# A change to a kernel

A Trainium2 kernel in Tile for eight cores. Each change is traced through the code before it is run; then its result is given, and at the end why.

## The inputs

From the reference program:

~~~python
kernel_name = 'mk_prb_d1_jaxref_r4_2d08ed'
~~~

The reference program's inputs, by name, type and shape, before any split over the cores:

~~~text
L0_attn_x: bfloat16 [4, 1024, 256]
L0_attn_conv_w: bfloat16 [256, 1, 4]
L0_attn_conv_b: bfloat16 [256]
L0_attn_Wd: bfloat16 [256, 256]
L0_attn_bd: bfloat16 [256]
L0_attn_Wb: bfloat16 [16, 256]
L0_attn_Wc: bfloat16 [16, 256]
L0_attn_log_a: bfloat16 [256, 16]
L0_attn_Wg: bfloat16 [256, 256]
L0_attn_bg: bfloat16 [256]
L0_attn_Wo: bfloat16 [256, 256]
L0_attn_bo: bfloat16 [256]
L0_ffn_kernel: bfloat16 [256, 256]
L0_ffn_bias: bfloat16 [256]
L0_ffn_a: bfloat16 [256, 16]
L0_ffn_b: bfloat16 [16, 256]
~~~

## The kernel

This version passes the check below. Lines that stand in the diff are not repeated here, as marked.

~~~python
import numpy as np
import ml_dtypes
from concourse import bass, mybir
from concourse.libnrt import (
    PhysicalAddress,
    get_dma_mask_from_physical,
    logical_to_physical_core_id,
)
F32 = mybir.dt.float32
BF16 = mybir.dt.bfloat16
ACT = mybir.ActivationFunctionType
ALU = mybir.AluOpType
AX = mybir.AxisListType
P = 128
# ... lines 15 to 30 stand in the diff
        "L0_attn_bd": ("hbm",),
        "L0_attn_log_a": ("hbm", None),
        "L0_attn_Wg": ("hbm", None),
        "L0_attn_bg": ("hbm",),
    }
def _mask(src_phys, dst_phys, count, taken):
    free = get_dma_mask_from_physical(src_phys, dst_phys) & ~taken
    mine = [e for e in range(16) if free >> e & 1][:count]
    assert len(mine) == count
    return sum(1 << e for e in mine)
def _arm_info(arm):
    slot = arm.node_id_4
    lg = arm.logical
    chip = lg - lg % 8
    phys = [logical_to_physical_core_id(chip + r, slot, trn_type="TRN2") for r in range(8)]
    return lg % 8, phys
def _send(nc, cc, arm, targets, sem, src_of, dst_of, count=None):
    me, phys = _arm_info(arm)
    taken = 0
    transfers = []
    per = count or 16 // len(targets(me))
    order = sorted(targets(me), key=lambda r: get_dma_mask_from_physical(phys[me], phys[r]).bit_count())
    for r in order:
        m = _mask(phys[me], phys[r], per, taken)
        taken |= m
        pa = PhysicalAddress.from_phys(phys[r], node_id=arm.node_id_4)
        transfers.append(
            bass.RemoteDMATransfer(
                dma_engine_mask=m,
                srcs=[src_of(me, r)],
                dsts=[bass.Dst(dst_of(me, r), rid=pa.rid, pnc=pa.pnc, write_sem=sem.sem)],
                alu_op=bass.HOSTGEN_ALU_COPY,
            )
        )
    cc.remote_dma_fused(transfers)
def kernel(tc, ins, outs):
    import contextlib
# ... lines 68 to 81 stand in the diff
        ps_y = st.enter_context(tc.tile_pool(name="psy", bufs=2, space=bass.MemoryType.PSUM))
# ... lines 83 to 95 stand in the diff
        nc.sync.dma_start(out=xs[:, 0:2, :], in_=xv[:, 0:2, :])
        kst = ld(nc.scalar, [P, P + 248], k_d[:, :], "kst")
# ... lines 98 to 109 stand in the diff
        nc.gpsimd.dma_start(out=bdg[:, 1:2], in_=ins["L0_attn_bg"].rearrange("(p o) -> p o", o=1))
        kern = ld(nc.sync, [P, 2, D], ins["L0_ffn_kernel"].rearrange("(h p) f -> p h f", p=P), "kern")
        wg = ld(nc.sync, [P, D], ins["L0_attn_Wg"][:, :], "wg")
        wo = ld(nc.sync, [P, 2, D], ins["L0_attn_Wo"].rearrange("(h p) f -> p h f", p=P), "wo")
        fa = ld(nc.sync, [P, 2, N], ins["L0_ffn_a"].rearrange("(h p) r -> p h r", p=P), "fa")
        fb = ld(nc.sync, [N, D], ins["L0_ffn_b"][:, :], "fb")
        brow = ctile([2, 2, D], BF16, "brow")
        for k, nm in enumerate(("L0_ffn_bias", "L0_attn_bo")):
            nc.sync.dma_start(
                out=brow[k : k + 1], in_=ins[nm].rearrange("(o d) -> o d", o=1).unsqueeze(1).to_broadcast([1, 2, D])
            )
# ... lines 121 to 129 stand in the diff
        )
        epst = ctile([P, 1], F32, "epst")
        nc.vector.memset(epst[:], 1e-5)
        xnT = ctile([P, 2, T + 4], BF16, "xnT")
        nc.vector.memset(xnT[:, :, 0:4], 0.0)
        ones2 = ctile([2, P], BF16, "ones2")
# ... lines 136 to 175 stand in the diff
                esel[:, k * 1024 : (k + 1) * 1024].rearrange("p (a b) -> p a b", b=N),
                ident[:, k * 64 : (k + 1) * 64].unsqueeze(2).to_broadcast([P, 64, N]),
            )
        cb = ctile([P, 2], F32, "cb")
        nc.gpsimd.tensor_copy(cb[:], cbt[:])
# ... lines 181 to 223 stand in the diff
                nc.vector.tensor_copy(
                    wbcT[:, i, h],
# ... lines 226 to 231 stand in the diff
        crep = ctile([P, T], BF16, "crep")
        def delta(c0, c1):
            pd = pf32("pd")
            for h in range(2):
                nc.tensor.matmul(pd[:, 0 : c1 - c0], wT[:, 0, h, :], xc[:, h, c0:c1], start=(h == 0), stop=(h == 1))
            nc.scalar.activation(dt[:, c0:c1], pd[:, 0 : c1 - c0], ACT.Softplus, bias=bd[:, 0:1])
        def umul(c0, c1):
            nc.vector.tensor_tensor(
                u[:, c0:c1], dt[:, c0:c1], xc[:, bass.ds(par_v, 1), c0:c1].squeeze(1), ALU.mult
            )
        def proj(i, c0, c1, copy):
            pb = pf32("pb")
            for h in range(2):
                nc.tensor.matmul(
                    pb[:, 0 : c1 - c0], wbcT[:, i, h].rearrange("p a b -> p (a b)"), xc[:, h, c0:c1],
                    start=(h == 0), stop=(h == 1),
# ... lines 248 to 406 stand in the diff
            nc.tensor.transpose(pt[:, h * P : (h + 1) * P], wg[:, h * P : (h + 1) * P], ident)
        nc.scalar.copy(wT[:, 1].rearrange("p b c -> p (b c)"), pt[:, 0 : 2 * P])
        def gates(c):
            pg = pf32("pg")
            for h in range(2):
                nc.tensor.matmul(
# ... lines 413 to 426 stand in the diff
        def ffn_transposes():
            pt = ptile()
            for h in range(2):
                nc.tensor.transpose(pt[0:N, h * P : (h + 1) * P], fa[:, h, :], ident)
            nc.scalar.copy(faT[:].rearrange("p a b -> p (a b)"), pt[0:N, 0 : 2 * P])
            pt = ptile()
            for h in range(2):
                for e in range(2):
                    nc.tensor.transpose(
                        pt[:, h * D + e * P : h * D + (e + 1) * P], wo[:, e, h * P : (h + 1) * P], ident
                    )
            nc.scalar.activation(woT[:].rearrange("p a b -> p (a b)"), pt[:, 0 : 2 * D], ACT.Copy, scale=0.5)
        def ffn_weights():
            pl = pf32("pl")
            for h in range(2):
                nc.tensor.matmul(pl[:, h * D : (h + 1) * D], faT[:, h, :], fb[:], start=True, stop=True)
            nc.vector.tensor_tensor(
                weff[:].rearrange("p a b -> p (a b)"), pl[:], qf[:].rearrange("p a b -> p (a b)"), ALU.add
# ... lines 445 to 455 stand in the diff
                    for h in range(2):
                        nc.tensor.matmul(
                            o[:, j, :], xo[:, h, 2 * k + j, :], weff[:, h, :],
# ... lines 459 to 537 stand in the diff
~~~

## The check

Each version is built for the chip and then run in the instruction-level simulator with its race detector on. The run must end, and the outputs must be finite and agree with the reference within bounds. A version can fail by a data race, a semaphore race, a deadlock, NaN or inf, wrong values, a read of memory that it has not written, or a refusal by the build. The simulator fills memory that was never written with NaN and refuses most reads of bytes that still belong to an earlier tile. Tile gives a tile its slot at its first write; tiles of one tag take their slots in the order in which the code first writes them, while other ready work may be reordered; a deadlock over slots is found when the kernel is built. The race detector takes semaphore waits and drains, with what follows from them, as order. Queue order serves between TensorE's matmuls and transposes, except in the row-tile case below; on another engine it does not order a compute instruction's write after an earlier compute instruction's read, whatever the distance. It also counts as data races, when nothing orders them, two engines on one PSUM bank and 32-partition quadrant, reads included; two matmuls from different row tiles of one tiling mode into one bank and quadrant; and two Pool instructions in which different Q7 cores both read or both write the same 16 partitions, the cores being counted from each operand's start partition. A wait on an engine's compute instruction covers its earlier compute instructions. Most reads of SBUF or PSUM bytes last written under another tensor's name are refused, padding included.

## Change 1, to the kernel above

~~~diff
--- before.py
+++ after.py
@@ -15,16 +15,23 @@
 D = 256
 N = 16
 T = 1024
-CH = 256
-NCH = T // CH
 G = 16
-GB = 4
-TPC = CH // P
-GT = G // GB
-W = CH + 2
 MAGIC = 12582912.0
+SIZES = (256, 256, 256, 128, 128)
+OFFS = (0, 256, 512, 768, 896)
+NCH = len(SIZES)
+CA = SIZES[0]
+SEG = 1040
+BATCHES = []
+for _c, _n in enumerate(SIZES):
+    _gb = 1024 // _n
+    for _g0 in range(0, G, _gb):
+        BATCHES.append((_c, _g0, _gb))
+NI = len(BATCHES)
+LAST = [max(i for i, b in enumerate(BATCHES) if b[0] == c) for c in range(NCH)]
+NB = 8
+NRING = 12
 def input_shard_spec():
-    half = ("hbm",)
     return {
         "L0_attn_x": (("core_a", "core_b"), None, None),
         "L0_attn_Wd": ("hbm", None),
@@ -68,14 +75,14 @@
     nc = tc.nc
     x = ins["L0_attn_x"]
     out = outs[0]
-    pool_eng = mybir.EngineType.Pool
     E = mybir.EngineType
+    pool_eng = E.Pool
     k_np = np.zeros((P, P + 248), dtype=ml_dtypes.bfloat16)
     for k in range(P):
         k_np[k, k] = 1
         k_np[k, P + 120 + k // N] = 1
     k_d = nc.inline_tensor(k_np, name="k_c")
-    ud = nc.dram_tensor("u_bounce", [NCH, 8, G, CH], BF16)
+    uds = [nc.dram_tensor(f"u_bounce{c}", [8, G, SIZES[c]], BF16) for c in range(NCH)]
     with contextlib.ExitStack() as st:
         const = st.enter_context(tc.tile_pool(name="const", bufs=1))
         ps = st.enter_context(tc.tile_pool(name="ps", bufs=4, space=bass.MemoryType.PSUM))
@@ -83,13 +90,17 @@
         ps_o = st.enter_context(tc.tile_pool(name="pso", bufs=2, space=bass.MemoryType.PSUM))
         def ctile(shape, dtype, name):
             return const.tile(shape, dtype, name=name)
-        zbuf = ctile([P, NCH, 2, P], BF16, "zbuf")
-        gbuf = ctile([P, NCH, 8, D], BF16, "gbuf")
+        def ptile():
+            return ps.tile([P, 1024], BF16, name="pt", tag="ps")
+        def pf32(name):
+            return ps.tile([P, 512], F32, name=name, tag="ps")
+        zbuf = ctile([P, 2, T // 2], BF16, "zbuf")
+        gbuf = ctile([P, 4, 8, D], BF16, "gbuf")
         st.enter_context(tc.manual_schedule(engines={E.Activation, E.DVE, E.Pool, E.PE, E.SP}))
         nc.scalar.preload_act_table_set("natural_log_exp_and_others")
-        def ld(eng, shape, src, name, dst=None):
+        def ld(eng, shape, src, name):
             t = ctile(shape, BF16, name)
-            eng.dma_start(out=t[:] if dst is None else dst(t), in_=src)
+            eng.dma_start(out=t[:], in_=src)
             return t
         xs = ctile([P, T // P, D], BF16, "xs")
         xv = x[0].rearrange("(j p) d -> p j d", p=P)
@@ -98,12 +109,12 @@
         ident = kst[:, 0:P]
         cw = ld(nc.scalar, [P, 2, 4], ins["L0_attn_conv_w"].rearrange("(h p) o k -> p h (o k)", p=P), "cw")
         nc.sync.dma_start(out=xs[:, 2:5, :], in_=xv[:, 2:5, :])
+        la = ld(nc.scalar, [G, P], ins["L0_attn_log_a"].rearrange("(g e) n -> g (e n)", g=G), "la")
         nc.sync.dma_start(out=xs[:, 5:8, :], in_=xv[:, 5:8, :])
         wd = ld(nc.sync, [P, D], ins["L0_attn_Wd"][:, :], "wd")
         wbc = ctile([2 * N, D], BF16, "wbc")
         nc.sync.dma_start(out=wbc[0:N, :], in_=ins["L0_attn_Wb"][:, :])
         nc.sync.dma_start(out=wbc[N : 2 * N, :], in_=ins["L0_attn_Wc"][:, :])
-        la = ld(nc.sync, [G, P], ins["L0_attn_log_a"].rearrange("(g e) n -> g (e n)", g=G), "la")
         cbt = ld(nc.gpsimd, [P, 2], ins["L0_attn_conv_b"].rearrange("(h p) -> p h", p=P), "cbt")
         bdg = ctile([P, 2], BF16, "bdg")
         nc.gpsimd.dma_start(out=bdg[:, 0:1], in_=ins["L0_attn_bd"].rearrange("(p o) -> p o", o=1))
@@ -121,9 +132,12 @@
         par_s = nc.sync.partition_id() % 2
         par_v = nc.vector.partition_id() % 2
         par_p = nc.gpsimd.partition_id() % 2
-        xres = ctile([P, NCH, D], BF16, "xres")
-        xr4 = x[0].rearrange("(c q p) d -> q p c d", c=NCH, q=2)
-        nc.sync.dma_start(out=xres[:], in_=xr4[bass.ds(par_s, 1)].squeeze(0))
+        xres = ctile([P, 4, D], BF16, "xres")
+        xr3 = x[0, 0:768].rearrange("(c q p) d -> q p c d", c=3, q=2)
+        nc.sync.dma_start(out=xres[:, 0:3], in_=xr3[bass.ds(par_s, 1)].squeeze(0))
+        for k in range(2):
+            xr1 = x[0, 768 + 128 * k : 896 + 128 * k].rearrange("(q p) d -> q p d", q=2)
+            nc.sync.dma_start(out=xres[64 * k : 64 * k + 64, 3, :], in_=xr1[bass.ds(par_s, 1)].squeeze(0))
         nc.gpsimd.memset(gbuf[:].rearrange("p a b c -> p (a b c)").bitcast(F32), 0.0)
         cc = st.enter_context(
             tc.collective(replica_groups=[list(range(8))], shared_outs=[zbuf[:], gbuf[:]], sems=2 * NCH)
@@ -136,40 +150,67 @@
         nc.vector.memset(ones2[:], 1.0)
         ones1 = ctile([1, P], BF16, "ones1")
         nc.vector.memset(ones1[:], 1.0)
-        NB = 8
-        da_all = ctile([P, NB, GB, W], BF16, "da")
-        bt_all = ctile([P, NB, GB, W], BF16, "bt")
+        da_all = ctile([P, NRING, SEG], BF16, "da")
+        bt_all = ctile([P, NRING, SEG], BF16, "bt")
         for t in (da_all, bt_all):
-            nc.gpsimd.memset(t[:, :, :, 0:2], 0.0)
-        das = [da_all[:, k] for k in range(NB)]
-        bts = [bt_all[:, k] for k in range(NB)]
-        hts = [ctile([P, GB, W], BF16, f"ht{k}") for k in range(4)]
-        hcs = [ctile([P, GB, CH], BF16, f"hc{k}") for k in range(4)]
-        urs = [ctile([P, GB, CH], BF16, f"ur{k}") for k in range(NCH * GT)]
+            for s0, s1, n in ((0, NB, 256), (NB, NRING, 128)):
+                w = n + 2
+                nc.gpsimd.memset(
+                    t[:, s0:s1, 0 : 1024 // n * w].rearrange("p s (g t) -> p s g t", t=w)[:, :, :, 0:2], 0.0
+                )
+        def seg(t, i):
+            c, g0, gb = BATCHES[i]
+            w = SIZES[c] + 2
+            slot = i % NB if SIZES[c] == 256 else NB + (i - LAST[2] - 1)
+            return t[:, slot, 0 : gb * w].rearrange("p (g t) -> p g t", t=w)
+        ht_all = ctile([P, 4, SEG], BF16, "ht")
+        hc_all = ctile([P, 4, 1024], BF16, "hc")
+        ur_all = ctile([P, NI, 1024], BF16, "ur")
+        def hseg(i):
+            c, g0, gb = BATCHES[i]
+            w = SIZES[c] + 2
+            return ht_all[:, i % 4, 0 : gb * w].rearrange("p (g t) -> p g t", t=w)
+        def cseg(i):
+            return hc_all[:, i % 4].rearrange("p (g t) -> p g t", t=SIZES[BATCHES[i][0]])
+        def useg(i):
+            return ur_all[:, i].rearrange("p (g t) -> p g t", t=SIZES[BATCHES[i][0]])
+        def tsl(i):
+            c = BATCHES[i][0]
+            return slice(OFFS[c], OFFS[c] + SIZES[c])
         stats = ctile([P, T // P, 6], F32, "stats")
         mv = ctile([P, T // P, 2], F32, "mv")
         rstd = ctile([P, T // P], F32, "rstd")
+        nmr = ctile([P, T // P], F32, "nmr")
         xn = ctile([P, T // P, D], BF16, "xn")
         def ln_stats(j):
             nc.vector.bn_stats(stats[:, j, :], xs[:, j, :])
             nc.vector.bn_aggr(mv[:, j, :], stats[:, j, :])
-        def ln_rstd(j0, j1):
-            nc.scalar.activation(rstd[:, j0:j1], mv[:, j0:j1, 1], ACT.Ln, bias=epst[:, 0:1])
-            nc.scalar.activation(rstd[:, j0:j1], rstd[:, j0:j1], ACT.Exp, scale=-0.5)
         def ln_apply(j):
             nc.vector.tensor_scalar(
                 xn[:, j, :], xs[:, j, :], mv[:, j, 0:1], rstd[:, j : j + 1], ALU.subtract, ALU.mult
             )
-        def ptile():
-            return ps.tile([P, 1024], BF16, name="pt", tag="ps")
-        def pf32(name):
-            return ps.tile([P, 512], F32, name=name, tag="ps")
         def xn_transpose(j0, j1, h, pt, o):
             for k, j in enumerate(range(j0, j1)):
                 nc.tensor.transpose(pt[:, o + k * P : o + (k + 1) * P], xn[:, j, h * P : (h + 1) * P], ident)
         for j in (0, 1):
             ln_stats(j)
-        ln_rstd(0, 2)
+        nc.scalar.activation(rstd[:, 0:2], mv[:, 0:2, 1], ACT.Ln, bias=epst[:, 0:1])
+        nc.scalar.activation(rstd[:, 0:2], rstd[:, 0:2], ACT.Exp, scale=-0.5)
+        cwd = ctile([P, 2, 4, P], BF16, "cwd")
+        cwf = ctile([P, 2, 4], F32, "cwf")
+        nc.vector.tensor_copy(cwf[:], cw[:])
+        def diag(h):
+            for k in range(4):
+                nc.vector.tensor_scalar(cwd[:, h, k, :], ident, cwf[:, h, k : k + 1], None, ALU.mult)
+        diag(0)
+        for j in (0, 1):
+            ln_apply(j)
+        diag(1)
+        pt = ptile()
+        for h in range(2):
+            xn_transpose(0, 2, h, pt, h * CA)
+        nc.vector.tensor_copy(xnT[:, 0, 4 : 4 + CA], pt[:, 0:CA])
+        nc.scalar.copy(xnT[:, 1, 4 : 4 + CA], pt[:, CA : 2 * CA])
         esel = ctile([P, G * P], BF16, "esel")
         for k in range(2):
             nc.gpsimd.tensor_copy(
@@ -181,43 +222,28 @@
         bd = ctile([P, 2], F32, "bd")
         nc.gpsimd.tensor_copy(bd[:], bdg[:])
         nc.gpsimd.tensor_scalar(bd[:, 1:2], bd[:, 1:2], 0.5, None, ALU.mult)
-        ln_stats(2)
-        for j in (0, 1):
-            ln_apply(j)
-        pt = ptile()
-        for h in range(2):
-            xn_transpose(0, 2, h, pt, h * CH)
-        nc.scalar.copy(xnT[:, 1, 4 : 4 + CH], pt[:, CH : 2 * CH])
-        cwd = ctile([P, 2, 4, P], BF16, "cwd")
-        cwf = ctile([P, 2, 4], F32, "cwf")
-        nc.vector.tensor_copy(cwf[:], cw[:])
-        for h in range(2):
-            for k in range(4):
-                nc.vector.tensor_scalar(cwd[:, h, k, :], ident, cwf[:, h, k : k + 1], None, ALU.mult)
-        nc.vector.tensor_copy(xnT[:, 0, 4 : 4 + CH], pt[:, 0:CH])
-        xc = ctile([P, 2, T], BF16, "xc")
-        def conv(h, c0, c1, pc):
-            for k in range(4):
-                nc.tensor.matmul(
-                    pc, cwd[:, h, k, :], xnT[:, h, 1 + k + c0 : 1 + k + c1], start=(k == 0), stop=(k == 3)
-                )
-        for j in range(3, 8):
-            ln_stats(j)
-        ln_rstd(2, 8)
         wT = ctile([P, 2, 2, P], BF16, "wT")
         wbcT = ctile([P, 2, 2, 8, N], BF16, "wbcT")
         acol = ctile([P, G], F32, "acol")
         pt = ptile()
+        nc.tensor.transpose(pt[:, 320 : 320 + G], la[:], ident[0:G, 0:G])
         for h in range(2):
             nc.tensor.transpose(pt[:, h * P : (h + 1) * P], wd[:, h * P : (h + 1) * P], ident)
         for h in range(2):
             nc.tensor.transpose(pt[:, 256 + h * 32 : 288 + h * 32], wbc[:, h * P : (h + 1) * P], ident[0:32, 0:32])
-        nc.tensor.transpose(pt[:, 320 : 320 + G], la[:], ident[0:G, 0:G])
         nc.scalar.activation(acol[:], pt[:, 320 : 320 + G], ACT.Exp)
+        xc = ctile([P, 2, T], BF16, "xc")
+        def conv(h, c0, c1, pc):
+            for k in range(4):
+                nc.tensor.matmul(
+                    pc, cwd[:, h, k, :], xnT[:, h, 1 + k + c0 : 1 + k + c1], start=(k == 0), stop=(k == 3)
+                )
         for h in range(2):
             pc = pf32("pc")
-            conv(h, 0, CH, pc[:, 0:CH])
-            nc.scalar.activation(xc[:, h, 0:CH], pc[:, 0:CH], ACT.Silu, bias=cb[:, h : h + 1])
+            conv(h, 0, CA, pc[:, 0:CA])
+            nc.scalar.activation(xc[:, h, 0:CA], pc[:, 0:CA], ACT.Silu, bias=cb[:, h : h + 1])
+        for j in (2, 3):
+            ln_stats(j)
         nc.vector.tensor_copy(wT[:, 0].rearrange("p b c -> p (b c)"), pt[:, 0 : 2 * P])
         for i in range(2):
             for h in range(2):
@@ -226,6 +252,18 @@
                     pt[:, 256 + h * 32 + i * N : 256 + h * 32 + (i + 1) * N].unsqueeze(1).to_broadcast([P, 8, N]),
                 )
         nc.vector.tensor_scalar(acol[:], acol[:], -1.0, None, ALU.mult)
+        for j in range(4, 8):
+            ln_stats(j)
+        def pow_rstd(j0, j1):
+            nc.gpsimd.tensor_scalar(rstd[:, j0:j1], mv[:, j0:j1, 1], 1e-5, -0.5, ALU.add, ALU.pow)
+        pow_rstd(2, 4)
+        pow_rstd(4, 8)
+        nc.gpsimd.tensor_tensor(nmr[:, 4:8], mv[:, 4:8, 0], rstd[:, 4:8], ALU.mult)
+        nc.gpsimd.tensor_scalar(nmr[:, 4:8], nmr[:, 4:8], -1.0, None, ALU.mult)
+        for j in range(4, 8):
+            nc.gpsimd.tensor_scalar(
+                xn[:, j, :], xs[:, j, :], rstd[:, j : j + 1], nmr[:, j : j + 1], ALU.mult, ALU.add
+            )
         dt = ctile([P, T], BF16, "dt")
         u = ctile([P, T], BF16, "u")
         brep = ctile([P, T], BF16, "brep")
@@ -248,159 +286,176 @@
                 )
             copy((brep, crep)[i][:, c0:c1], pb[:, 0 : c1 - c0])
         def spread(i):
-            c, gb = divmod(i, GT)
-            for k in range(GB):
-                g = gb * GB + k
+            c, g0, gb = BATCHES[i]
+            for k in range(gb):
+                g = g0 + k
                 nc.sync.dma_start(
-                    out=urs[i][:, k, :],
-                    in_=u[8 * g : 8 * g + 8, c * CH : (c + 1) * CH].unsqueeze(1).to_broadcast([8, N, CH]),
+                    out=useg(i)[:, k, :],
+                    in_=u[8 * g : 8 * g + 8, tsl(i)].unsqueeze(1).to_broadcast([8, N, SIZES[c]]),
                 )
         def bounce(c):
+            nc.sync.dma_start(out=uds[c].rearrange("e g t -> g e t"), in_=u[:, OFFS[c] : OFFS[c] + SIZES[c]])
+        def spread2(i):
+            c, g0, gb = BATCHES[i]
             nc.sync.dma_start(
-                out=ud[c].rearrange("e g t -> g e t"), in_=u[:, c * CH : (c + 1) * CH]
-            )
-        def spread2(i):
-            c, gb = divmod(i, GT)
-            nc.sync.dma_start(
-                out=urs[i][:].rearrange("p k t -> p (k t)"),
-                in_=ud[c, :, gb * GB : (gb + 1) * GB, :]
-                .rearrange("e k t -> e (k t)").unsqueeze(1).to_broadcast([8, N, GB * CH]),
-            )
-        def gsel(g):
-            return esel[:, g * P : (g + 1) * P]
-        def replicate(src, i, k2, name):
-            c, gb = divmod(i, GT)
+                out=ur_all[:, i],
+                in_=uds[c][:, g0 : g0 + gb, :].rearrange("e k t -> e (k t)").unsqueeze(1).to_broadcast([8, N, 1024]),
+            )
+        def replicate(src, i, k0, name):
+            c, g0, gb = BATCHES[i]
+            n = SIZES[c]
             pr = pf32(name)
-            for k in range(2):
-                nc.tensor.matmul(
-                    pr[:, k * CH : (k + 1) * CH], gsel(gb * GB + 2 * k2 + k), src[:, c * CH : (c + 1) * CH],
-                    start=True, stop=True,
+            for k in range(512 // n):
+                g = g0 + k0 + k
+                nc.tensor.matmul(
+                    pr[:, k * n : (k + 1) * n], esel[:, g * P : (g + 1) * P], src[:, tsl(i)], start=True, stop=True
                 )
             return pr
         def decay(i):
-            gb = i % GT
-            da = das[i % NB]
-            for k2 in range(GB // 2):
-                pdr = replicate(dt, i, k2, "pdr")
-                for k in range(2):
-                    g = gb * GB + 2 * k2 + k
+            c, g0, gb = BATCHES[i]
+            n = SIZES[c]
+            da = seg(da_all, i)
+            for k0 in range(0, gb, 512 // n):
+                pdr = replicate(dt, i, k0, "pdr")
+                for k in range(512 // n):
+                    g = g0 + k0 + k
                     nc.scalar.activation(
-                        da[:, 2 * k2 + k, 2:W], pdr[:, k * CH : (k + 1) * CH], ACT.Exp, scale=acol[:, g : g + 1]
+                        da[:, k0 + k, 2:], pdr[:, k * n : (k + 1) * n], ACT.Exp, scale=acol[:, g : g + 1]
                     )
+        def rep_t(t, i, gb):
+            return t[:, tsl(i)].unsqueeze(1).to_broadcast([P, gb, SIZES[BATCHES[i][0]]])
         def bmul(i, eng):
-            sl = slice(i // GT * CH, (i // GT + 1) * CH)
+            eng.tensor_tensor(seg(bt_all, i)[:, :, 2:], useg(i), rep_t(brep, i, BATCHES[i][2]), ALU.mult)
+        def bmul_ps(i):
+            for k0 in (0, 2):
+                pu = replicate(u, i, k0, "pu")
+                nc.vector.tensor_tensor(
+                    seg(bt_all, i)[:, k0 : k0 + 2, 2:], pu[:].rearrange("p (k t) -> p k t", k=2), rep_t(brep, i, 2),
+                    ALU.mult,
+                )
+        def scan(i, k0=0, k1=None):
+            k1 = BATCHES[i][2] if k1 is None else k1
+            nc.vector.tensor_tensor_scan(
+                hseg(i)[:, k0:k1].rearrange("p g t -> p (g t)"), seg(da_all, i)[:, k0:k1].rearrange("p g t -> p (g t)"),
+                seg(bt_all, i)[:, k0:k1].rearrange("p g t -> p (g t)"), 0.0, ALU.mult, ALU.add,
+            )
+        def carry(i):
+            c, g0, gb = BATCHES[i]
+            if c + 1 == NCH:
+                return
+            for i2, (c2, h0, hb) in enumerate(BATCHES):
+                if c2 == c + 1 and max(g0, h0) < min(g0 + gb, h0 + hb):
+                    a, b = max(g0, h0), min(g0 + gb, h0 + hb)
+                    nc.vector.tensor_copy(
+                        seg(bt_all, i2)[:, a - h0 : b - h0, 1], hseg(i)[:, a - g0 : b - g0, SIZES[c] + 1]
+                    )
+        def cmul(i, eng, k0=0, k1=None):
+            k1 = BATCHES[i][2] if k1 is None else k1
             eng.tensor_tensor(
-                bts[i % NB][:, :, 2:W], urs[i][:], brep[:, sl].unsqueeze(1).to_broadcast([P, GB, CH]), ALU.mult
-            )
-        def bmul_ps(i):
-            sl = slice(i // GT * CH, (i // GT + 1) * CH)
-            for k2 in range(GB // 2):
-                pu = replicate(u, i, k2, "pu")
-                nc.vector.tensor_tensor(
-                    bts[i % NB][:, 2 * k2 : 2 * k2 + 2, 2:W], pu[:].rearrange("p (k t) -> p k t", k=2),
-                    brep[:, sl].unsqueeze(1).to_broadcast([P, 2, CH]), ALU.mult,
-                )
-        def scan(i):
-            nc.vector.tensor_tensor_scan(
-                hts[i % 4][:].rearrange("p g t -> p (g t)"), das[i % NB].rearrange("p g t -> p (g t)"),
-                bts[i % NB].rearrange("p g t -> p (g t)"), 0.0, ALU.mult, ALU.add,
-            )
-        def carry(i):
-            if i + GT < NCH * GT:
-                nc.vector.tensor_copy(bts[(i + GT) % NB][:, :, 1], hts[i % 4][:, :, W - 1])
-        def cmul(i, eng, k0=0, k1=GB):
-            sl = slice(i // GT * CH, (i // GT + 1) * CH)
-            eng.tensor_tensor(
-                hcs[i % 4][:, k0:k1], hts[i % 4][:, k0:k1, 2:W],
-                crep[:, sl].unsqueeze(1).to_broadcast([P, k1 - k0, CH]), ALU.mult,
+                cseg(i)[:, k0:k1], hseg(i)[:, k0:k1, 2:], rep_t(crep, i, k1 - k0), ALU.mult
             )
         pys = {}
-        def reduce(i, k0=0, k1=GB):
-            c, gb = divmod(i, GT)
-            if gb == 0 and k0 == 0:
-                pys[c] = ps_y.tile([P, CH], F32, name="py", tag="py")
+        def reduce(i, k0=0, k1=None):
+            c, g0, gb = BATCHES[i]
+            k1 = gb if k1 is None else k1
+            if g0 + k0 == 0:
+                pys[c] = ps_y.tile([P, 512], F32, name="py", tag="py")
             for k in range(k0, k1):
-                g = gb * GB + k
-                nc.tensor.matmul(
-                    pys[c][:], kst[:, P + 120 - 8 * g : P + 248 - 8 * g], hcs[i % 4][:, k, :],
+                g = g0 + k
+                nc.tensor.matmul(
+                    pys[c][:, 0 : SIZES[c]], kst[:, P + 120 - 8 * g : P + 248 - 8 * g], cseg(i)[:, k, :],
                     start=(g == 0), stop=(g == G - 1),
                 )
-        delta(0, CH)
-        proj(0, 0, CH, nc.vector.tensor_copy)
-        proj(1, 0, CH, nc.vector.tensor_copy)
-        for j in range(2, 8):
+        delta(0, CA)
+        proj(0, 0, CA, nc.vector.tensor_copy)
+        proj(1, 0, CA, nc.vector.tensor_copy)
+        umul(0, CA)
+        spread(2)
+        spread(3)
+        bmul_ps(0)
+        decay(0)
+        amax = ctile([P, 1], BF16, "amax")
+        nc.vector.tensor_reduce(amax[:], kern[:].rearrange("p a b -> p (a b)"), AX.X, ALU.max, apply_absolute_value=True)
+        scan(0)
+        cmul(0, nc.gpsimd)
+        bmul_ps(1)
+        decay(1)
+        for j in (2, 3):
             ln_apply(j)
+        carry(0)
+        decay(2)
+        ptb = []
         for h in range(2):
             pt = ptile()
             xn_transpose(2, 8, h, pt, 0)
-            nc.vector.tensor_copy(xnT[:, h, 4 + CH : 4 + T], pt[:, 0 : T - CH])
-        umul(0, CH)
-        spread(2)
-        spread(3)
-        amax = ctile([P, 1], BF16, "amax")
-        nc.vector.tensor_reduce(amax[:], kern[:].rearrange("p a b -> p (a b)"), AX.X, ALU.max, apply_absolute_value=True)
-        bmul_ps(0)
-        decay(0)
-        bmul_ps(1)
-        decay(1)
-        decay(2)
+            ptb.append(pt)
+        nc.vector.tensor_copy(xnT[:, 0, 4 + CA : 4 + T], ptb[0][:, 0 : T - CA])
+        scan(1)
+        cmul(1, nc.gpsimd)
+        nc.vector.tensor_copy(xnT[:, 1, 4 + CA : 4 + T], ptb[1][:, 0 : T - CA])
+        decay(3)
         pcs = []
         for h in range(2):
             pc = ps_o.tile([P, 512], F32, name="pcb", tag="po")
-            conv(h, CH, 3 * CH, pc[:])
+            conv(h, CA, CA + 512, pc[:])
             pcs.append(pc)
-            if h == 0:
-                decay(3)
-        pc2 = pf32("pc")
-        for h in range(2):
-            conv(h, 3 * CH, T, pc2[:, h * CH : (h + 1) * CH])
-        scan(0)
-        cmul(0, nc.gpsimd)
-        bmul(2, nc.vector)
-        carry(0)
         pt = ptile()
         nc.tensor.transpose(pt[0:1, 0:P], amax[:], ident)
         am1 = ctile([1, 1], BF16, "am1")
+        bmul(2, nc.vector)
+        carry(1)
         nc.vector.tensor_reduce(am1[:], pt[0:1, 0:P], AX.X, ALU.max)
+        pc2 = pf32("pc")
+        for h in range(2):
+            conv(h, CA + 512, T, pc2[:, h * 256 : (h + 1) * 256])
         pm = pf32("pm")
         nc.tensor.matmul(pm[:, 0:1], ones1[:], am1[:], start=True, stop=True)
-        scan(1)
-        cmul(1, nc.gpsimd)
-        bmul(3, nc.vector)
-        carry(1)
+        for h in range(2):
+            nc.scalar.activation(xc[:, h, CA : CA + 512], pcs[h][:], ACT.Silu, bias=cb[:, h : h + 1])
+        for h in range(2):
+            nc.scalar.activation(xc[:, h, CA + 512 : T], pc2[:, h * 256 : (h + 1) * 256], ACT.Silu, bias=cb[:, h : h + 1])
+        scan(2)
+        cmul(2, nc.gpsimd)
         sc = ctile([P, 1], F32, "sc")
         nc.vector.tensor_scalar(sc[:], pm[:, 0:1], float(np.float32(1.0) / np.float32(7.0)), None, ALU.mult)
+        bmul(3, nc.vector)
         isc = ctile([P, 1], F32, "isc")
         nc.vector.reciprocal(isc[:], sc[:])
-        for h in range(2):
-            nc.scalar.activation(xc[:, h, CH : 3 * CH], pcs[h][:], ACT.Silu, bias=cb[:, h : h + 1])
-        for h in range(2):
-            nc.scalar.activation(xc[:, h, 3 * CH : T], pc2[:, h * CH : (h + 1) * CH], ACT.Silu, bias=cb[:, h : h + 1])
-        delta(CH, 3 * CH)
-        delta(3 * CH, T)
-        proj(0, CH, 3 * CH, nc.scalar.copy)
-        scan(2)
-        cmul(2, nc.gpsimd)
+        carry(2)
+        delta(CA, CA + 512)
+        delta(CA + 512, T)
+        proj(0, CA, CA + 512, nc.scalar.copy)
         reduce(0)
-        reduce(1)
-        carry(2)
         scan(3)
+        qf = ctile([P, 2, D], F32, "qf")
+        nc.gpsimd.tensor_scalar(qf[:], kern[:], isc[:, 0:1], MAGIC, ALU.mult, ALU.add)
+        nc.gpsimd.tensor_scalar(qf[:], qf[:], -MAGIC, -8.0, ALU.add, ALU.max)
+        nc.gpsimd.tensor_scalar(qf[:], qf[:], 7.0, sc[:, 0:1], ALU.min, ALU.mult)
         cmul(3, nc.gpsimd)
-        umul(CH, 3 * CH)
-        umul(3 * CH, T)
+        xo = ctile([P, 2, 4, P], BF16, "xo")
+        xw = xnT[:, :, 4 : 4 + 768].rearrange("p h (c q t) -> p h c q t", c=3, q=2)
+        nc.gpsimd.tensor_copy(xo[:, :, 0:3].unsqueeze(3), xw[:, :, :, bass.ds(par_p, 1), :])
+        xw = xnT[:, :, 4 + 768 : 4 + T].rearrange("p h (c q t) -> p h c q t", c=2, q=2)
+        nc.gpsimd.tensor_copy(
+            xo[:, :, 3].rearrange("p h (c t) -> p h c t", c=2).unsqueeze(3), xw[:, :, :, bass.ds(par_p, 1), :]
+        )
+        umul(CA, CA + 512)
+        umul(CA + 512, T)
         for c in range(1, NCH):
             bounce(c)
-        for i in range(GT + 2, NCH * GT):
-            spread2(i)
-        bmul_ps(GT)
-        decay(GT)
+            for i in range(NI):
+                if BATCHES[i][0] == c and i not in (4, 5):
+                    spread2(i)
+        bmul_ps(4)
+        decay(4)
         carry(3)
-        bmul_ps(GT + 1)
-        proj(1, CH, 3 * CH, nc.scalar.copy)
-        decay(GT + 1)
+        bmul_ps(5)
+        proj(1, CA, CA + 512, nc.scalar.copy)
+        decay(5)
+        reduce(1)
         reduce(2)
-        proj(0, 3 * CH, T, nc.scalar.copy)
-        proj(1, 3 * CH, T, nc.scalar.copy)
+        proj(0, CA + 512, T, nc.scalar.copy)
+        proj(1, CA + 512, T, nc.scalar.copy)
         gate = ctile([P, T], F32, "gate")
         pt = ptile()
         for h in range(2):
@@ -413,14 +468,6 @@
                     pg[:], wT[:, 1, h, :], xnT[:, h, 4 + c * 512 : 4 + (c + 1) * 512], start=(h == 0), stop=(h == 1)
                 )
             nc.scalar.activation(gate[:, c * 512 : (c + 1) * 512], pg[:], ACT.Tanh, bias=bd[:, 1:2], scale=0.5)
-        qf = ctile([P, 2, D], F32, "qf")
-        nc.gpsimd.tensor_scalar(qf[:], kern[:], isc[:, 0:1], None, ALU.mult)
-        nc.gpsimd.tensor_scalar(qf[:], qf[:], MAGIC, None, ALU.add)
-        nc.gpsimd.tensor_scalar(qf[:], qf[:], -MAGIC, -8.0, ALU.add, ALU.max)
-        nc.gpsimd.tensor_scalar(qf[:], qf[:], 7.0, sc[:, 0:1], ALU.min, ALU.mult)
-        xo = ctile([P, 2, NCH, P], BF16, "xo")
-        xw = xnT[:, :, 4 : 4 + T].rearrange("p h (c q t) -> p h c q t", c=NCH, q=2)
-        nc.gpsimd.tensor_copy(xo[:].unsqueeze(3), xw[:, :, :, bass.ds(par_p, 1), :])
         faT = ctile([N, 2, P], BF16, "faT")
         weff = ctile([P, 2, D], BF16, "weff")
         woT = ctile([P, 2, D], BF16, "woT")
@@ -445,11 +492,15 @@
             )
         po = []
         def base():
-            for k in range(NCH // 2):
+            for k in range(2):
                 o = ps_o.tile([P, 2, D], F32, name="po", tag="po")
                 nc.tensor.matmul(
                     o[:].rearrange("p a b -> p (a b)"), ones2[:], brow[:].rearrange("p a b -> p (a b)"),
                     start=True, stop=False, skip_group_check=True,
+                )
+                nc.tensor.matmul(
+                    o[:].rearrange("p a b -> p (a b)"), ident, xres[:, 2 * k : 2 * k + 2].rearrange("p a b -> p (a b)"),
+                    start=False, stop=False, skip_group_check=True,
                 )
                 for j in range(2):
                     po.append(o[:, j, :])
@@ -459,79 +510,90 @@
                             start=False, stop=False, skip_group_check=True,
                         )
         z = ctile([P, T], BF16, "z")
-        osb = ctile([P, NCH, D], BF16, "osb")
-        ov = out.rearrange("b (c q p) d -> c q p b d", c=NCH, q=2)
+        osb = ctile([P, 4, D], BF16, "osb")
+        def rows(c):
+            return (c, slice(0, P)) if c < 3 else (3, slice(64 * (c - 3), 64 * (c - 2)))
         def zmul(c):
-            sl = slice(c * CH, (c + 1) * CH)
-            nc.vector.scalar_tensor_tensor(z[:, sl], gate[:, sl], 1.0, pys[c][:], ALU.add, ALU.mult)
+            sl = slice(OFFS[c], OFFS[c] + SIZES[c])
+            nc.vector.scalar_tensor_tensor(z[:, sl], gate[:, sl], 1.0, pys[c][:, 0 : SIZES[c]], ALU.add, ALU.mult)
         def zsend(c):
+            hw = SIZES[c] // 2
+            o = OFFS[c] // 2
             for arm in tc.SwitchCoreId([pool_eng], n=512):
                 _send(
                     nc, cc, arm,
                     lambda me: [me - me % 2, me - me % 2 + 1],
                     cc.sems[2 * c],
-                    lambda me, r: z[:, c * CH + (r % 2) * P : c * CH + (r % 2 + 1) * P],
-                    lambda me, r: zbuf[:, c, me % 2, :],
-                )
-            cc.wait_inc(cc.sems[2 * c], 16, acquire=[zbuf[:, c]])
+                    lambda me, r: z[:, OFFS[c] + (r % 2) * hw : OFFS[c] + (r % 2 + 1) * hw],
+                    lambda me, r: zbuf[:, me % 2, o : o + hw],
+                )
+            cc.wait_inc(cc.sems[2 * c], 16, acquire=[zbuf[:, :, o : o + hw]])
         def omul(c):
-            for h in range(2):
-                nc.tensor.matmul(
-                    po[c], zbuf[:, c, h, :], woT[:, h, :], start=False, stop=True, skip_group_check=True
-                )
-            nc.vector.tensor_tensor(osb[:, c], po[c], xres[:, c], ALU.add)
+            hw = SIZES[c] // 2
+            o = OFFS[c] // 2
+            s, pr = rows(c)
+            for h in range(2):
+                nc.tensor.matmul(
+                    po[s][pr], zbuf[:, h, o : o + hw], woT[:, h, :], start=False, stop=True, skip_group_check=True
+                )
+            nc.scalar.copy(osb[pr, s], po[s][pr])
         def osend(c):
+            s, pr = rows(c)
             for arm in tc.SwitchCoreId([pool_eng], n=512):
                 _send(
                     nc, cc, arm,
                     lambda me: [me - me % 8],
                     cc.sems[2 * c + 1],
-                    lambda me, r: osb[:, c],
-                    lambda me, r: gbuf[:, c, me, :],
+                    lambda me, r: osb[pr, s],
+                    lambda me, r: gbuf[pr, s, me, :],
                     count=8,
                 )
                 if arm.logical % 8 == 0:
-                    cc.wait_inc(cc.sems[2 * c + 1], 64, acquire=[gbuf[:, c]])
+                    cc.wait_inc(cc.sems[2 * c + 1], 64, acquire=[gbuf[pr, s]])
         def store(c):
-            gv = gbuf[:, c].rearrange("p (b q) d -> p b q d", q=2)
+            s, pr = rows(c)
+            hw = SIZES[c] // 2
             for q in range(2):
-                (nc.sync, nc.scalar)[q if c == NCH - 1 else 0].dma_start(out=ov[c, q], in_=gv[:, :, q, :])
-        NI = NCH * GT
-        on_pool = {8, 11, 13}
-        for i in range(GT, NI):
+                o = OFFS[c] + q * hw
+                (nc.sync, nc.scalar)[q if c == NCH - 1 else 0].dma_start(
+                    out=out[:, o : o + hw, :].rearrange("b p d -> p b d"),
+                    in_=gbuf[pr, s].rearrange("p (b q) d -> p b q d", q=2)[:, :, q, :],
+                )
+        events = []
+        for c in range(NCH):
+            events.append((LAST[c] + 2, lambda c=c: (zmul(c), zsend(c))))
+            events.append((LAST[c] + 3, lambda c=c: (omul(c), osend(c))))
+            events.append((LAST[c] + 5, lambda c=c: store(c)))
+        events.sort(key=lambda e: e[0])
+        on_pool = {7, 9, 11, 13}
+        for i in range(4, NI):
             if i + 2 < NI:
                 decay(i + 2)
-            scan(i)
+            if i < NI - 1:
+                scan(i)
+            else:
+                scan(i, 0, 4)
+                scan(i, 4, 8)
             if i + 2 in on_pool:
                 bmul(i + 2, nc.gpsimd)
             if i < NI - 1:
                 cmul(i, nc.gpsimd)
+            else:
+                cmul(i, nc.gpsimd, 0, 4)
+                cmul(i, nc.vector, 4, 8)
             if i + 2 < NI and i + 2 not in on_pool:
                 bmul(i + 2, nc.vector)
             carry(i)
             reduce(i - 1)
-            c, r = divmod(i, GT)
-            if i == GT:
+            if i == 4:
                 gates(0)
                 ffn_transposes()
-            if i == GT + 1:
+            if i == 5:
                 gates(1)
                 ffn_weights()
                 base()
-            if c > 0 and r == 1:
-                zmul(c - 1)
-                zsend(c - 1)
-            if c > 0 and r == 2:
-                omul(c - 1)
-                osend(c - 1)
-            if c > 1 and r == 0:
-                store(c - 2)
-        for k in range(0, GB, 2):
-            cmul(NI - 1, nc.vector, k, k + 2)
-            reduce(NI - 1, k, k + 2)
-        zmul(NCH - 1)
-        zsend(NCH - 1)
-        store(NCH - 2)
-        omul(NCH - 1)
-        osend(NCH - 1)
-        store(NCH - 1)
+            while events and events[0][0] <= i:
+                events.pop(0)[1]()
+        reduce(NI - 1)
+        while events:
+            events.pop(0)[1]()
~~~

### Trace

1. Hunks in order.
 - Constants: `SIZES=(256,256,256,128,128)`, `BATCHES`, `LAST`, `NB=8`, `NRING=12`; `half` removed.
 - DRAM: five `u_bounce{c}` tensors replace one. `zbuf` becomes [P,2,512]; `gbuf` stays [P,4,8,D]. `la` moves to the Activation queue.
 - `xres` is loaded by three DMAs. `da_all`/`bt_all` become 12-slot rings; `ht`, `hc` and `ur` become single tiles.
 - LayerNorm: `rstd` for tiles 2..7 comes from Pool with `ALU.pow`; Pool applies tiles 4..7.
 - Weight transposes are reordered, and `spread`, `decay`, `scan`, `carry`, `cmul`, `reduce` are rewritten on `BATCHES`.
 - The pre-loop order changes; `qf` and `xo` move earlier.
 - `base` adds `xres` by an identity matmul. `omul`/`osend`/`store` use partition halves for chunks 3 and 4. An `events` list drives the tail.

2. Batch arithmetic. Chunks 0..2 have `_gb = 4`, giving i=0..11; chunks 3 and 4 have `_gb = 8`, giving 12,13 and 14,15. So NI=16 and LAST=[3,7,11,13,15]. `SEG = 1040` equals 8·130, and 4·258=1032 fits. The slot expression gives i%8 for 0..11 and `NB + (i - LAST[2] - 1)` = 8..11 for 12..15. No index leaves the ring.

3. Are the leading columns of every segment written? The memset pairs are slots 0..7 with w=258 and slots 8..11 with w=130, columns 0:2, in both tiles. Decay and bmul fill `2:`. `scan` therefore reads only written elements of `da` and `bt`; the 8 spare elements of a 256 slot are outside `0 : gb * w`.

4. Does the carry reach the right batch before its scan? i=4 writes column 1 of batch 8 (slot 0), whose former user was scan(0). Across the size change, batch 8 has groups 0..4 and meets 12, writing `[0:4]`; 9 writes `[4:8]` of 12; 10 and 11 do the same for 13. The source column `SIZES[c]+1` is 257, the last of 258. Then 12→14 and 13→15. Carry(11) is issued at i=11, before scan(13). Column 0 resets the state, since da=bt=0 there. The chunk-0 slots still hold zero in column 1 when scanned, because carry(4) comes later.

5. Could a four-deep ring be overwritten early? scan(4) takes `ht` slot 0 after cmul(0) and carry(0). cmul(4) takes `hc` slot 0, and reduce(0) is already issued. At the end cmul(15) takes slot 3; reduce(11) was issued at i=12. All four precede in code order and touch the same tiles, so their dependencies are recorded. For i=15 the two scans cover groups 0..4 and 4..8; Pool and VectorE cmul write disjoint halves, and `reduce(15)` follows both.

6. PSUM tag `py`, two slots. py2 is first written by reduce(8) at i=9; py0's reader zmul(0) is at event 5. py3: reduce(12) at i=13, zmul(1) at 9. py4: reduce(14) at i=15, zmul(2) at 13. zmul(3) is at 15, after reduce(13) at 14; zmul(4) at 17 runs after the loop and after reduce(15). No slot waits on a later reader.

7. Tag `ps`, four slots, under `manual_schedule`. A cycle needs a tile whose last reader is coded after the first write of the fourth tile behind it. The weight `pt` is followed by two `pc` before its last readers. The two `ptb` tiles are both read before `decay(3)`. The amax `pt` is read by `am1` before `pc2`; `pc2` and `pm` are read before the next `delta`. At most three are open, so the question closes. Tag `po`: two `pcb`, read by Silu, precede the two `po`.

8. Are inputs of the moved work ready? `umul(0, CA)` and `proj` precede `bmul_ps(0)`. `xn_transpose(2, 8, ...)` follows ln_apply(2), ln_apply(3) and the Pool writes of 4..7. `pow_rstd` follows ln_stats(2..7). `qf` follows `isc`. `xo` follows both xnT copies. `brep[256:768]` is written before `bmul_ps(4)`; the rest of `brep` and `crep` before the loop. `spread2` covers 6..15; 2 and 3 use `spread`; 0, 1, 4, 5 use `bmul_ps`. Every `ur` slot read is filled.

9. Operand legality on Pool. All new Pool operands are SBUF tiles; none is PSUM. The two pointer scalars `rstd` and `nmr` are both F32. `ALU.pow` on Pool is new here; the Trainium skill does not say whether it is refused, and nothing printed shows a refusal. Numerically, (var+1e-5)^-0.5 equals the former Ln/Exp result. `nmr` = -mean·rstd gives the same normalised value. Fusing MAGIC into the first `qf` op keeps scale followed by add.

10. Can the output bank lose its accumulation? The Trainium skill's PSUM page says a `first_mm` matmul clears the bits of the whole bank on the quadrants written. Only the `ones2` matmul has `start=True`, over all 512 columns and 128 partitions. The identity matmul with `xres`, `weff` and `omul` then add. `omul(3)` writes `po[3][0:64]`, `omul(4)` writes `po[3][64:128]`: M=64, output starting at partition 0 or 64, a legal column tile, with K=128 throughout. The ScalarE copy reads that half; same-bank accesses are kept in order within one tensor.

11. Do token rows agree? For chunks 3 and 4, `xres` partitions 64k..64k+63 hold rows 768+128k+64q onward; `xo[:, :, 3]` has column 64c+t of the same rows; `zsend` sends z columns OFFS+(r%2)·64 into `zbuf[:, me % 2, o:o+64]` with o=384, 448. `store` writes `OFFS[c] + q*hw`. All four agree. For chunk 0, hw=128 and o=0; for chunk 2, o=256, so chunks do not overlap.

12. Semaphores: `sems=2 * NCH` is now 10, and indices run to 9. Each zsend uses 8 engines from each of two senders, total 16. osend has `count=8` and eight senders, total 64. Each semaphore is used for one chunk. Every core's send precedes its wait, and the acquired regions `zbuf[:, :, o:o+hw]` and `gbuf[pr, s]` are exactly what arrives.

13. The bounce: `uds[c].rearrange` is applied to a tensor rather than to an indexed view. Tensors carry `rearrange`, and [8,16,n] as g e t orders rows as u's 8g+e. `spread2` merges k and t contiguously to 1024. Each read follows its bounce on tracked bytes.

14. Space: the rings grow from 33,024 to 49,920 bytes; the printed tiles total roughly 175 KiB, well below the about 208 KiB that the Trainium skill gives as usable.

15. No step ended in a fault. The riskiest new access is the half-partition `omul(4)` into the bank shared with slots 2 and 3; it is closed by the single `start=True` in `base` and by `rows(c)` giving partitions 64..127. Remaining doubt lies in `ALU.pow` on Pool and the tensor-level `rearrange`, either of which would be a build refusal. The forecast is a pass.

Verdict before the run: it passes the check (chance of passing: 80 in 100).

### Result

The version was refused by the build.

~~~text
AssertionError: tensor_scalar on nc.gpsimd: op0=add and op1=pow must each be one of bypass, add, subtract, mult, max, min, is_equal, is_gt, is_ge, is_le, is_lt, the Pool engine's TENSOR_SCALAR op set (neuron-cc: NCC_IXCG966 "Instruction engine check failed (Pool)"; a bit-vector op pair is a Vector-engine-only form there, NCC_IBIR766). not_equal and the bit-vector ops run on nc.vector.tensor_scalar; divide, pow, mod and abs_max on neither engine's tensor_scalar
~~~

## Trying a fix

The build refuses a `tensor_scalar` on `nc.gpsimd` with op0=add and op1=pow: `pow` is outside the Pool engine's listed set, and on neither engine's `tensor_scalar`. The change brought it in with `pow_rstd`, whose line passes `1e-5, -0.5, ALU.add, ALU.pow`; the first call, `pow_rstd(2, 4)`, already trips it and `pow_rstd(4, 8)` would too. Steps 9 and 15 left this open as a doubt. A repair must supply (var + 1e-5)^-0.5 for tiles 2 to 7 before `ln_apply` and the Pool normalisation read `rstd`. Moving the line to VectorE would be refused as well. ScalarE can do it with `Ln`, bias `epst`, then `Exp` at scale -0.5, the pair still used for tiles 0 and 1. The other printed Pool `tensor_scalar` lines use only mult, add, max and min, and stand.

~~~diff
--- before.py
+++ after.py
@@ -255,8 +255,9 @@
         for j in range(4, 8):
             ln_stats(j)
-        def pow_rstd(j0, j1):
-            nc.gpsimd.tensor_scalar(rstd[:, j0:j1], mv[:, j0:j1, 1], 1e-5, -0.5, ALU.add, ALU.pow)
-        pow_rstd(2, 4)
-        pow_rstd(4, 8)
+        def ln_rstd(j0, j1):
+            nc.scalar.activation(rstd[:, j0:j1], mv[:, j0:j1, 1], ACT.Ln, bias=epst[:, 0:1])
+            nc.scalar.activation(rstd[:, j0:j1], rstd[:, j0:j1], ACT.Exp, scale=-0.5)
+        ln_rstd(2, 4)
+        ln_rstd(4, 8)
         nc.gpsimd.tensor_tensor(nmr[:, 4:8], mv[:, 4:8, 0], rstd[:, 4:8], ALU.mult)
         nc.gpsimd.tensor_scalar(nmr[:, 4:8], nmr[:, 4:8], -1.0, None, ALU.mult)
~~~

No `pow` remains, and both activations have the operand forms that the passing version used for `rstd`. ScalarE waits for `ln_stats(2)` to `ln_stats(7)`, coded earlier on VectorE; the only ScalarE result that VectorE needs before them is `acol` or an earlier one, so no cycle forms. No tile or bank is added. What the refusal may have hidden remains: the tensor-level `rearrange` on `uds[c]`, and the half-partition sends and matmuls of chunks 3 and 4. Chance of passing: 72 in 100.

The patched version passed the check.

The pass confirms that `pow` was the only refusal and that `ln_rstd` on ScalarE serves tiles 2 to 7; the patched version was not run on a chip. The patch cures the fault. It gives up one part of the change, the computing of `rstd` on Pool, so two Ln and Exp pairs on ScalarE do what one pair did before the change; Pool still computes `nmr` and normalises tiles 4 to 7.

## Why change 1 failed

The deciding rule comes from the build's own message: each operation of a Pool `tensor_scalar` must be in a fixed set. It is a test of the instruction's form, so no shape, slot or ordering enters into it. Before the change every `rstd` came from ScalarE activations, and the change kept that only for tiles 0 and 1.

On a chip. The build refuses this version, so no program exists and nothing reaches a chip.

The trace in hindsight. Step 9 went wrong. It named the operand, "`ALU.pow` on Pool is new here", then moved on because "nothing printed shows a refusal". That assumed a `tensor_scalar` operation is accepted unless a page forbids it, and the numerical equality set down next says nothing about legality. Step 15 repeated the doubt, named a build refusal, and still forecast a pass.

The printed code held a hint: every other `nc.gpsimd.tensor_scalar` in the diff of change 1 uses mult, add, max or min, and the old `rstd` avoided a power by Ln and Exp. That is a warning, not proof; the operation list itself first appears in the message.

The other doubt of step 15, `rearrange` called on `uds[c]`, was no fault: the patched version keeps those lines and passed. So did the half-partition `omul(4)` that the step called the riskiest access.

To carry over. When a change moves arithmetic to Pool, check each `op0` and `op1` of a new `tensor_scalar` against the operations that form accepts; pow is not among them, and by the message VectorE's `tensor_scalar` does not take it either, whereas Ln followed by Exp with `scale=-0.5` on ScalarE gives the same inverse square root and passed.
